# A change to a kernel

A Trainium2 kernel in Tile. Each change is traced through the code before it is run; then its result is given, and at the end why.

## The inputs

The reference program's inputs, by name, type and shape:

~~~text
L0_attn_hidden_states: float32 [2, 1024, 256]
L0_attn_Wqkv_w: float32 [4096, 256]
L0_attn_Wqkv_b: float32 [4096]
L0_attn_lambda_q1: float32 [128]
L0_attn_lambda_k1: float32 [128]
L0_attn_lambda_q2: float32 [128]
L0_attn_lambda_k2: float32 [128]
L0_attn_subln_w: float32 [256]
L0_attn_out_w: float32 [256, 2048]
L0_attn_out_b: float32 [256]
L0_ffn_W1: float32 [1024, 256]
L0_ffn_W2: float32 [256, 1024]
L0_ffn_W3: float32 [1024, 256]
L1_attn_Wq: float32 [256, 256]
L1_attn_bq: float32 [256]
L1_attn_Wk: float32 [256, 256]
L1_attn_bk: float32 [256]
L1_attn_Wv: float32 [256, 256]
L1_attn_bv: float32 [256]
L1_attn_Wo: float32 [256, 256]
L1_attn_bo: float32 [256]
L1_ffn_w12: float32 [8, 256, 256]
L1_ffn_w3: float32 [8, 256, 128]
L1_ffn_router_w: float32 [8, 256]
L1_ffn_expert_bias: float32 [8]
L1_ffn_sw1: float32 [1024, 256]
L1_ffn_sw2: float32 [1024, 256]
L1_ffn_sw3: float32 [256, 1024]
~~~

## The kernel

This version passes the check below. Parts that the changes do not touch are left out, as marked.

~~~python
import math
from collections import deque
from contextlib import ExitStack
from functools import partial
import concourse.bass as bass
import concourse.tile as tile
from concourse import mybir
from concourse.masks import make_identity
from concourse._compat import with_exitstack
F32 = mybir.dt.float32
F32R = mybir.dt.float32r
U32 = mybir.dt.uint32
BF16 = mybir.dt.bfloat16
AF = mybir.ActivationFunctionType
ALU = mybir.AluOpType
AX = mybir.AxisListType
PSUM = bass.MemoryType.PSUM
P = 128
B, S, D = 2, 1024, 256
NT = B * S
NCH = NT // P
NB = NT // 512
CB = S // P
EPS = 1e-5
NEG = -1.0e30
G = 4
HD = 128
LAMBDA_INIT = 0.8 - 0.6 * math.exp(-0.3 * 1)
QSCALE = HD ** -0.5
FF = 1024
NF = FF // P
NH, DH = 16, 16
NTL = 2
RD = 4 * DH
RS = 126
RM = RS + 2
HQ = 4
E = 8
NS = 2 * NT // P + E - 1
def spread(main, *others):
    n = len(main)
    done = [0] * len(others)
    for i, step in enumerate(main):
        step()
        for j, o in enumerate(others):
            want = (i + 1) * len(o) // n
            while done[j] < want:
                o[done[j]]()
                done[j] += 1
@with_exitstack
def block_kernel(ctx: ExitStack, tc: tile.TileContext, t: dict, out: bass.AP):
    nc = tc.nc
    const = ctx.enter_context(tc.tile_pool(name="const", bufs=1))
    xpool = ctx.enter_context(tc.tile_pool(name="xpool", bufs=1))
    xtp = ctx.enter_context(tc.tile_pool(name="xtp", bufs=4))
    small = ctx.enter_context(tc.tile_pool(name="small", bufs=4))
    wf = ctx.enter_context(tc.tile_pool(name="wf", bufs=1))
    psum = {}
    def banks(stack, name, wide, tags):
        pool = stack.enter_context(tc.tile_pool(name=name, bufs=1, space=PSUM))
        psum.update(pool=pool, wide=wide, bank=(8 - 2 * wide) // len(tags))
        psum.update(tags=tags, next=0)
    def ps_wide(name):
        return psum["pool"].tile([P, 2, 512], F32, tag="s", name=name, bufs=psum["wide"])
    def ps_bank(name, tag=None):
        if tag is None:
            tag = psum["tags"][psum["next"] % len(psum["tags"])]
            psum["next"] += 1
        return psum["pool"].tile([P, 512], F32, tag=tag, name=name, bufs=psum["bank"])
    xs = [xpool.tile([P, D], F32, tag=f"x{c}", name=f"x{c}") for c in range(NCH)]
    def load_x(chunks):
        for c in chunks:
            nc.sync.dma_start(out=xs[c], in_=t["x"][c * P : (c + 1) * P, :])
    load_x(range(4))
    ctx.enter_context(tc.manual_schedule(engines={mybir.EngineType.PE}))
    ident = const.tile([P, P], F32, tag="ident", name="ident")
    make_identity(nc, ident)
    mask_qk = const.tile([P, P], F32, tag="mask_qk", name="mask_qk")
    nc.gpsimd.memset(mask_qk, 0.0)
    nc.gpsimd.affine_select(
        out=mask_qk, in_=mask_qk, compare_op=ALU.is_ge, fill=NEG, base=0,
        pattern=[[-1, P]], channel_multiplier=1,
    )
    mask_kq = const.tile([P, P], F32, tag="mask_kq", name="mask_kq")
    nc.gpsimd.memset(mask_kq, 0.0)
    nc.gpsimd.affine_select(
        out=mask_kq, in_=mask_kq, compare_op=ALU.is_ge, fill=NEG, base=0,
        pattern=[[1, P]], channel_multiplier=-1,
    )
    neg_half = const.tile([P, 2], F32, tag="neg_half", name="neg_half")
    nc.gpsimd.memset(neg_half, -0.5)
    def load(pool, shape, src, name, tag=None, bufs=None):
        w = pool.tile(shape, F32, tag=tag or name, name=name, bufs=bufs)
        nc.sync.dma_start(out=w, in_=src)
        return w
    def rsqrt(dst, src, scale, n):
        nc.gpsimd.tensor_scalar(dst, src, scale, EPS, ALU.mult, ALU.add)
        nc.gpsimd.tensor_tensor(dst, dst, neg_half[:, :n], ALU.pow)
    def layernorm(xc, dst=None):
        st = small.tile([P, 6], F32, tag="ln_st", name="ln_st")
        nc.vector.bn_stats(st, xc)
        mv = small.tile([P, 2], F32, tag="ln_mv", name="ln_mv")
        nc.vector.bn_aggr(mv, st)
        rs = small.tile([P, 1], F32, tag="ln_rs", name="ln_rs")
        rsqrt(rs, mv[:, 1:2], 1.0, 1)
        nc.vector.tensor_scalar(
            xc if dst is None else dst, xc, mv[:, 0:1], rs, ALU.subtract, ALU.mult
        )
    def transposed(blk):
        xt = xtp.tile([P, 2, 512], F32, tag="xt", name=f"xt{blk}")
        pt = ps_wide("pxt")
        for kc in range(2):
            for c in range(4):
                nc.tensor.transpose(
                    pt[:, kc, c * P : (c + 1) * P],
                    xs[blk * 4 + c][:, kc * P : (kc + 1) * P],
# ... lines 117 to 121 left out
    def project(dst, w, cols, xt):
        for kc in range(2):
            nc.tensor.matmul(
                dst, lhsT=w[:, kc, cols], rhs=xt[:, kc, :], start=kc == 0, stop=kc == 1
            )
    l0 = ExitStack()
    banks(l0, "ps0", 2, ["po", "m"])
    wgp = l0.enter_context(tc.tile_pool(name="wgp", bufs=2))
    l0c = l0.enter_context(tc.tile_pool(name="l0c", bufs=1))
    qkv = l0.enter_context(tc.tile_pool(name="qkv", bufs=2))
    wk = l0.enter_context(tc.tile_pool(name="wk", bufs=2))
    def load_group(g, queue=nc.sync):
        wg = wgp.tile([P, 2, 1024], F32, tag="wg", name=f"wg{g}")
        queue.dma_start(out=wg, in_=t["wqkv"][g])
        return wg
# ... lines 137 to 148 left out
    bqs = l0c.tile([P, 16], F32, tag="bqs", name="bqs")
    nc.vector.tensor_scalar(bqs, bqk[:, :16], QSCALE, None, ALU.mult)
    lprod = l0c.tile([P, 2, HD], F32, tag="lprod", name="lprod")
    nc.vector.tensor_tensor(lprod, lam4[:, 0:2, :], lam4[:, 2:4, :], ALU.mult)
    lsum = l0c.tile([P, 2], F32, tag="lsum", name="lsum")
    nc.vector.tensor_reduce(lsum, lprod, AX.X, ALU.add)
    lexp = l0c.tile([P, 2], F32, tag="lexp", name="lexp")
    nc.scalar.activation(lexp, lsum, AF.Exp)
    neglam = l0c.tile([P, 1], F32, tag="neglam", name="neglam")
# ... lines 158 to 167 left out
    def hadamard_w2():
        raw = qkv.tile([P, NF, D], F32, tag="w", name="w2raw")
        nc.sync.dma_start(out=raw, in_=t["w2"].rearrange("(c p) n -> p c n", p=P))
        tmp = qkv.tile([P, NF, D], F32, tag="w", name="w2tmp")
        dst = wf.tile([P, NF, D], F32, tag="wc", name="w2h")
        def step(f2):
            pw = ps_bank("pw2", "m")
            for i in range(2):
                nc.tensor.matmul(
                    pw[:, i * D : (i + 1) * D], lhsT=had, rhs=raw[:, 2 * f2 + i, :],
                    start=True, stop=True,
                )
            nc.scalar.copy(
                tmp[:, 2 * f2 : 2 * f2 + 2, :].rearrange("p c n -> p (c n)"), pw
            )
            if f2 == NF // 2 - 1:
                butterflies()
        def butterflies():
            src, to = tmp, dst
            for h in (1, 2, 4):
                sv = src.rearrange("p (a two h) n -> p a two (h n)", two=2, h=h)
                tv = to.rearrange("p (a two h) n -> p a two (h n)", two=2, h=h)
                nc.gpsimd.tensor_tensor(tv[:, :, 0], sv[:, :, 0], sv[:, :, 1], ALU.add)
                nc.gpsimd.tensor_tensor(tv[:, :, 1], sv[:, :, 0], sv[:, :, 1], ALU.subtract)
                src, to = to, src
        return dst, [partial(step, f2) for f2 in range(NF // 2)]
    def l0_block(g, b):
        blk = dict(g=g, b=b, q=[[None, None], [None, None]], k=[None, None], v=[None, None])
        def q_step(n, hh, m):
            if m == 0:
                blk["q"][n][hh] = qkv.tile(
                    [P, 2, 512], F32, tag=f"q{n}", name=f"q{g}{b}{n}{hh}", bufs=(4, 2)[n]
                )
            i = 2 * hh + m
            pq = ps_bank("pq", "m")
            project(pq, wgs[g], bass.ts(i, P), xts[2 * b + n])
            nc.scalar.activation(
                blk["q"][n][hh][:, m, :], pq, AF.Identity,
                bias=bqs[:, 4 * g + i : 4 * g + i + 1], scale=QSCALE,
            )
        def k_step(n, m):
            if m == 0:
                blk["k"][n] = qkv.tile([P, 2, 512], F32, tag=f"k{n}", name=f"k{g}{b}{n}", bufs=2 - n)
            pk = ps_bank("pk", "m")
            project(pk, wgs[g], bass.ds(512 + m * P, P), xts[2 * b + n])
            j = 16 + 2 * g + m
            nc.vector.tensor_scalar(
                blk["k"][n][:, m, :], pk, bqk[:, j : j + 1], None, ALU.add
            )
        def v_step(n, half):
            if half == 0:
                blk["v"][n] = qkv.tile([P, 4, D], F32, tag=f"v{n}", name=f"v{g}{b}{n}", bufs=2 - n)
            pv = ps_bank("pv", "m").rearrange("p (i n) -> p i n", i=2)
            for i in range(2):
                for kc in range(2):
                    nc.tensor.matmul(
                        pv[:, i, :], lhsT=xts[2 * b + n][:, kc, bass.ts(2 * half + i, P)],
                        rhs=wgs[g][:, kc, 768:1024], start=kc == 0, stop=kc == 1,
# ... lines 226 to 230 left out
        def half(n):
            return [
                partial(q_step, n, 0, 0), partial(k_step, n, 0), partial(q_step, n, 0, 1),
                partial(k_step, n, 1), partial(v_step, n, 0), partial(q_step, n, 1, 0),
                partial(q_step, n, 1, 1), partial(v_step, n, 1),
            ]
        blk["steps"] = [half(0), half(1)]
        return blk
    def l0_step(blk, qi, hh, pair):
# ... lines 240 to 243 left out
        ssum = small.tile([P, 2], F32, tag="ssum", name="ssum")
        def scores(m):
            sc = ps_wide("sc")
            scf = sc.rearrange("p a n -> p (a n)")
            for k0 in range(0, w, 512):
                k1 = min(k0 + 512, w)
                nc.tensor.matmul(
                    scf[:, k0:k1], lhsT=blk["q"][n][hh][:, m, bass.ts(qi % 4, P)],
                    rhs=blk["k"][k0 // 512][:, m, : k1 - k0], start=True, stop=True,
                )
            nc.vector.tensor_tensor(
                scf[:, w - P : w], scf[:, w - P : w], mask_qk, ALU.add
            )
            nm = small.tile([P, 1], F32, tag="nm", name="nm")
            nc.vector.tensor_reduce(nm, scf[:, :w], AX.X, ALU.max, negate=True)
            e = wk.tile([P, S], F32, tag=f"e{m}", name=f"e{m}", bufs=3 - m)
            nc.scalar.activation(
# ... lines 261 to 263 left out
            if m == 1:
                es = hold["e"]
                rr = small.tile([P, 2], F32, tag="rr", name="rr")
                nc.vector.reciprocal(rr, ssum)
                cf = small.tile([P, 1], F32, tag="cf", name="cf")
# ... lines 269 to 275 left out
        def turn(half):
# ... lines 277 to 280 left out
            if half == 0:
                hold["pT"] = wk.tile([P, S], F32, tag="pT", name="pT")
# ... lines 283 to 285 left out
            for i in range(i1):
                nc.tensor.transpose(pt[:, bass.ts(i, P)], p[:, bass.ts(k0 + i, P)], ident)
            if half == 0:
                nc.scalar.copy(pT[:, : i1 * P], pt[:, : i1 * P])
            else:
                nc.vector.tensor_copy(pT[:, 512 : 512 + i1 * P], pt[:, : i1 * P])
        def values():
            if hh == 0:
                pair["po"] = ps_bank("po", "po")
            po = pair["po"]
            for kc in range(qi + 1):
                nc.tensor.matmul(
                    po[:, hh * D : (hh + 1) * D], lhsT=hold["pT"][:, bass.ts(kc, P)],
                    rhs=blk["v"][kc // 4][:, kc % 4, :], start=kc == 0, stop=kc == qi,
                )
            if hh == 1:
                norm()
        def norm():
            po, r1 = pair["po"], pair["r1"]
            ss = small.tile([P, 2], F32, tag="ss", name="ss")
            sq = wk.tile([P, D], F32, tag="sq", name="sq", bufs=1)
# ... lines 307 to 311 left out
            rs = small.tile([P, 2], F32, tag="rs", name="rs")
            rsqrt(rs, ss, 1.0 / D, 2)
            nc.gpsimd.tensor_tensor(rs, rs, r1, ALU.mult)
            on = pair["on"] = wk.tile([P, 4, P], F32, tag="on", name="on")
# ... lines 316 to 321 left out
    def l0_out(blk, qi, pair):
        g, c = blk["g"], blk["b"] * CB + qi
        def turn():
            pt = ps_bank("pot", "m")
            for i in range(4):
                nc.tensor.transpose(pt[:, bass.ts(i, P)], pair["on"][:, i, :], ident)
            oT = pair["oT"] = wk.tile([P, 4, P], F32, tag="oT", name="oT")
            nc.scalar.copy(oT.rearrange("p c n -> p (c n)"), pt)
        def product():
            py = ps_bank("py", "m")
            for i in range(4):
                nc.tensor.matmul(
                    py[:, :D], lhsT=pair["oT"][:, i, :], rhs=outw[:, 4 * g + i, :],
                    start=i == 0, stop=i == 3,
                )
            nc.vector.tensor_tensor(xs[c], xs[c], py[:, :D], ALU.add)
            if g == G - 1:
                layernorm(xs[c])
        return turn, product
    def gated(sgs, hT, wa, cols_a, wb, cols_b, xt):
        def step(f):
            pg = ps_wide("pg")
            project(pg[:, 0, :], wa, cols_a(f), xt)
            project(pg[:, 1, :], wb, cols_b(f), xt)
            sg = sgs()
            nc.scalar.activation(sg, pg[:, 0, :], AF.Sigmoid)
            nc.vector.tensor_tensor(sg, sg, pg[:, 0, :], ALU.mult)
            nc.vector.tensor_tensor(hT(f), sg, pg[:, 1, :], ALU.mult)
        return [partial(step, f) for f in range(NF)]
    def f0_down(blk, hT):
        def step(c):
            po = ps_bank("pd")
            for f in range(NF):
                nc.tensor.matmul(
                    po[:, :D], lhsT=hT(f)[:, bass.ts(c, P)], rhs=w2h[:, f, :],
                    start=f == 0, stop=f == NF - 1,
                )
            xc = xs[4 * blk + c]
            nc.vector.tensor_tensor(xc, xc, po[:, :D], ALU.add)
            layernorm(xc)
        return [partial(step, c) for c in range(4)]
    blocks = [l0_block(g, b) for g in range(G) for b in range(B)]
    def turn_x(blk):
        xts[blk] = transposed(blk)
        for c in range(4 * blk, 4 * blk + 4):
            nc.gpsimd.tensor_tensor(xs[c], xs[c], outb, ALU.add)
# ... lines 368 to 370 left out
    turn_x(1)
    fill = deque()
    for i, blk in enumerate(blocks):
        fill.extend(blk["steps"][1])
        if i + 1 < len(blocks):
            fill.extend(blocks[i + 1]["steps"][0])
    flow = deque()
    outs = deque()
# ... lines 379 to 395 left out
            scores(1)
        values()
        if product:
            product()
        if ended:
            outs.append(ended)
    for i, blk in enumerate(blocks):
        g, b = blk["g"], blk["b"]
        if b == 0 and g + 1 < G:
            wgs.append(load_group(g + 1))
        if i == 0:
            w2h, hadamard = hadamard_w2()
        for qi in range(CB):
            if i == 0 and qi == 3:
                turn_x(2)
            if i == 0 and qi == 6:
                turn_x(3)
            pair = {"r1": small.tile([P, 2], F32, tag="r1", name="r1", bufs=6)}
            for hh in range(2):
                scores, turn, values = l0_step(blk, qi, hh, pair)
                if i == 1 and hadamard:
                    hadamard.pop(0)()
                l0_round(scores, fill)
                flow.append((turn, values, l0_out(blk, qi, pair) if hh else None))
    xt = transposed(0)
    h0 = [qkv.tile([P, NF // 2, 512], F32, tag="w", name=f"h0{i}") for i in range(2)]
    f0 = deque(
        gated(
            lambda: wk.tile([P, S], F32, tag="e1", name="sg")[:, :512],
            lambda f: h0[f // 4][:, f % 4, :], w1, lambda f: bass.ts(f, P),
            w3, lambda f: bass.ts(f, P), xt,
        )
    )
    while flow:
        l0_round(None, f0)
    flow.extend([(lambda half: None, lambda: None, None)] * 4)
    while outs:
        l0_round(None, f0)
    while f0:
        f0.popleft()()
    for step in f0_down(0, lambda f: h0[f // 4][:, f % 4, :]):
        step()
    l0.close()
    wl = ctx.enter_context(tc.tile_pool(name="wl", bufs=1))
    wq = load(wl, [P, 2, D], t["wq"].rearrange("(k p) f -> p k f", p=P), "wq")
    wkk = load(wl, [P, 2, D], t["wk"].rearrange("(k p) f -> p k f", p=P), "wkk")
    wv = load(wl, [P, 2, D], t["wv"].rearrange("(k p) f -> p k f", p=P), "wv")
    wo = load(wl, [P, 2, D], t["wo"].rearrange("(k p) f -> p k f", p=P), "wo")
    bq1 = load(wl, [P, NTL], t["bq1"], "bq1")
    bk1 = load(wl, [P, NTL], t["bk1"], "bk1")
    slope = load(wl, [P, 1], t["slope"], "slope")
    sgn = load(wl, [P, 2], t["sgn"], "sgn")
    bv1 = load(wl, [P, D], t["bv1"].partition_broadcast(P), "bv1")
    bo1 = load(wl, [P, D], t["bo1"].partition_broadcast(P), "bo1")
    wr = load(wl, [P, 2, E], t["wr"].rearrange("(k p) e -> p k e", p=P), "wr")
    be = load(wl, [P, E], t["be"].partition_broadcast(P), "be")
    big = ctx.enter_context(tc.tile_pool(name="big", bufs=1))
    def hidden(i):
        return big.tile([P, NF, 512], F32, tag=f"big{i % 3}", name="hidden")
    banks(ctx, "ps1", 3, ["po", "m"])
    rt = ctx.enter_context(tc.tile_pool(name="rt", bufs=1))
    chosen = rt.tile([P, 2, NCH, E], F32, tag="chosen", name="chosen")
    used = rt.tile([P, NCH, E], F32, tag="used", name="used")
    share = rt.tile([P, 2, NCH], F32, tag="share", name="share")
    slot = rt.tile([P, 2, NCH], U32, tag="slot", name="slot")
    wrow = rt.tile([P, NS], U32, tag="wrow", name="wrow")
    ones = rt.tile([P, P], F32, tag="ones", name="ones")
    nc.gpsimd.memset(ones, 1.0)
    earlier = rt.tile([P, P], F32, tag="earlier", name="earlier")
    nc.gpsimd.affine_select(
        out=earlier, in_=ones, compare_op=ALU.is_ge, fill=0.0, base=-1,
        pattern=[[1, P]], channel_multiplier=-1,
    )
    steps = rt.tile([P, NS], F32, tag="steps", name="steps")
    nc.gpsimd.iota(
        steps, pattern=[[P, NS]], base=0, channel_multiplier=0,
        allow_small_or_imprecise_dtypes=True,
    )
    lane = rt.tile([P, 1], F32, tag="lane", name="lane")
    nc.gpsimd.iota(
        lane, pattern=[[0, 1]], base=0, channel_multiplier=1,
        allow_small_or_imprecise_dtypes=True,
    )
    mid = ExitStack()
    l1c = mid.enter_context(tc.tile_pool(name="l1c", bufs=1))
    w1p = mid.enter_context(tc.tile_pool(name="w1p", bufs=2))
    identb = l1c.tile([P, P], BF16, tag="identb", name="identb")
    nc.vector.tensor_copy(identb, ident)
    maskb = l1c.tile([P, 2, P], BF16, tag="maskb", name="maskb")
    nc.vector.tensor_copy(maskb[:, 0, :], mask_qk)
    nc.vector.tensor_copy(maskb[:, 1, :], mask_kq)
    va = l1c.tile([P, CB, NH, 32], F32, tag="va", name="va")
    nc.gpsimd.memset(va, 0.0)
    nc.gpsimd.memset(va[:, :, :, DH : DH + 1], 1.0)
    al = l1c.tile([P, S], F32, tag="al", name="al")
    nc.gpsimd.iota(
        al, pattern=[[1, S]], base=-(S - 1), channel_multiplier=0,
        allow_small_or_imprecise_dtypes=True,
    )
    nc.gpsimd.tensor_scalar(al, al, slope, None, ALU.mult)
    alh = w1p.tile([P, S], F32R, tag="pe", name="alh", bufs=5)
    nc.scalar.activation(alh, al, AF.Identity, scale=sgn[:, 0:1])
    nc.gpsimd.tensor_scalar(al, al, sgn[:, 1:2], None, ALU.mult)
    nc.gpsimd.tensor_tensor(al.bitcast(F32R), al, alh.bitcast(F32), ALU.add)
    xg = tc.dram_tile([NS * P, D], F32, name="xg")
    yg = tc.dram_tile([NS * P, D], F32, name="yg")
    zero = l1c.tile([P, D], F32, tag="zero", name="zero")
    nc.gpsimd.memset(zero, 0.0)
    cleared = [
        nc.sync.dma_start(out=xg[j * P : (j + 1) * P, :], in_=zero) for j in range(NS)
    ]
    def temp(name):
        return w1p.tile([P, 2, 512], F32, tag="pe", name=name, bufs=5)
    def half_temp():
        return temp("sg")[:, 0, :]
    def f0_gated(blk, to):
        xt = transposed(blk)
        hT = hidden(blk - 1)
        to.append(lambda f: hT[:, f, :])
        return gated(
            half_temp, to[-1],
            w1, lambda f: bass.ts(f, P), w3, lambda f: bass.ts(f, P), xt,
        )
    def l1_begin(b, xt2):
        def turn(n):
            xt2.append(transposed(2 * b + n))
            for c in range(4 * n, 4 * n + 4):
                nc.gpsimd.tensor_tensor(xs[b * CB + c], xs[b * CB + c], bo1, ALU.add)
        return [partial(turn, n) for n in range(2)]
    NQ = NH // HQ
    def l1_values(xt2):
        def step(n):
            pv = ps_wide("pv1").rearrange("p a (b n) -> p (a b) n", b=2)
            for c in range(4):
                for kc in range(2):
                    nc.tensor.matmul(
                        pv[:, c, :], lhsT=xt2[n][:, kc, bass.ts(c, P)],
                        rhs=wv[:, kc, :], start=kc == 0, stop=kc == 1,
                    )
            for c in range(4):
                nc.vector.tensor_tensor(
                    va[:, 4 * n + c, :, :DH],
                    pv[:, c, :].rearrange("p (h e) -> p h e", e=DH),
                    bv1.rearrange("p (h e) -> p h e", e=DH),
                    ALU.add,
                )
        return [partial(step, n) for n in range(2)]
    def l1_project(tl, xt2, qk):
        def side(i, n):
            w, bias = ((wq, bq1), (wkk, bk1))[i]
            if n == 0:
                qk.append(w1p.tile([P, 2, S], F32R, tag=f"hl{i}", name=f"hl{i}", bufs=1))
            hi, lo = (qk[i][:, e, n * 512 : (n + 1) * 512] for e in range(2))
            pq = ps_bank("pq1", "m")
            project(pq, w, bass.ts(tl, P), xt2[n])
            nc.scalar.activation(hi, pq, AF.Identity, bias=bias[:, tl : tl + 1])
            nc.vector.scalar_tensor_tensor(
                lo, pq, bias[:, tl : tl + 1], hi.bitcast(F32), ALU.add, ALU.subtract
            )
        return [partial(side, i, n) for i in range(2) for n in range(2)]
    parts = [None] * 4
    def l1_parts(i):
        pool = big if i else l1c
        parts[i] = pool.tile([P, 2, 2, S], F32R, tag=f"big{i - 1}", name=f"qk{i}")
        for e in range(2):
            for r, v in ((RD, 1.0 - e), (RD + 32, 1.0 * e)):
                nc.gpsimd.memset(parts[i][r : r + 32, e, :, :].bitcast(F32), v)
    def l1_stack(u, qk):
        def pair(p):
            q, k = (a.bitcast(F32) for a in qk)
            to_ = parts[2 * (u % 2) + p].bitcast(F32)
            rows = []
            for j in range(2):
                n = HQ * (u % NQ) + 2 * p + j
                rows.append(slice(DH * (n % 8), DH * (n % 8) + DH))
                nc.sync.dma_start(out=to_[:32, 1, j, :], in_=k[rows[j]])
                nc.sync.dma_start(out=to_[RD : RD + 2, 1, j, :], in_=al[2 * n : 2 * n + 2])
            nc.gpsimd.tensor_copy(
                to_[32:64, 1, :, :].bitcast(F32R), to_[:32, 1, :, :].bitcast(F32R)
            )
            for j in range(2):
                for i in range(2):
                    nc.sync.dma_start(
                        out=to_[32 * i : 32 * i + 32, 0, j, :],
                        in_=q[rows[j], i : i + 1].to_broadcast([DH, 2, S]),
                    )
        return [partial(pair, p) for p in range(2)]
    def l1_maxima(u):
        mx = small.tile([P, CB, HQ], F32, tag="mx", name="mx", bufs=2)
        mp = small.tile([P, 2, 2, 2, 2, 4], F32, tag="mp", name="mp", bufs=2)
        def chunk(qi, k0, p, halves):
            w = (qi + 1) * P
            k1 = min(k0 + 512, w)
            sc = ps_wide("sm")
            st = parts[2 * (u % 2) + p]
            for j in range(2):
                nc.tensor.matmul(
                    sc[:, j, : k1 - k0], lhsT=st[:RS, 0, j, bass.ts(qi, P)],
                    rhs=st[:RS, 1, j, k0:k1], start=True, stop=k1 < w,
                )
                if k1 == w:
                    nc.tensor.matmul(
                        sc[:, j, k1 - k0 - P : k1 - k0], lhsT=identb, rhs=maskb[:, 0, :],
                        start=False, stop=True,
                    )
            to = mx[:, qi, 2 * p : 2 * p + 2]
            if w > 512:
                to = small.tile([P, 2], F32, tag=f"mx{k0}", name="mxp")
                halves.append(to)
            nc.vector.tensor_reduce(
                to.unsqueeze(2), sc[:, :, : k1 - k0], AX.X, ALU.max, negate=True
            )
            if len(halves) == 2:
                nc.vector.tensor_tensor(
                    mx[:, qi, 2 * p : 2 * p + 2], halves[0], halves[1], ALU.min
                )
        def split(p, half):
            m = mx[:, 4 * half : 4 * half + 4, 2 * p : 2 * p + 2].rearrange("p i h -> p h i")
            hi, lo = mp[:, p, half, :, 0, :], mp[:, p, half, :, 1, :]
            nc.vector.tensor_copy(hi.bitcast(F32R), m)
            nc.vector.tensor_tensor(lo, m, hi, ALU.subtract)
        def splits(p, halves):
            for half in halves:
                split(p, half)
        def turn(p, halves):
            n = 16 * len(halves)
            pm = ps_bank("pm", "m")
            nc.tensor.transpose(
                pm[:n, :P],
                mp[:, p, halves[-1] : halves[0] + 1].rearrange("p a h e i -> p (a h e i)"),
                ident,
            )
            mT = w1p.tile([32, P], F32, tag="mT", name="mT")
            nc.scalar.copy(mT[:n], pm[:n, :P])
            for half in halves:
                for j in range(2):
                    r = 16 * (half - halves[-1]) + 8 * j
                    nc.sync.dma_start(
                        out=parts[2 * (u % 2) + p][
                            RS:RM, 0, j, half * 512 : (half + 1) * 512
                        ].bitcast(F32),
                        in_=mT[r : r + 8, :],
                    )
        out = []
        for p, halves in (0, (1, 0)), (1, (1,)), (1, (0,)):
            steps = []
            for half in halves:
                for qi in range(4 * half, 4 * half + 4):
                    two = []
                    for k0 in reversed(range(0, (qi + 1) * P, 512)):
                        steps.append(partial(chunk, qi, k0, p, two))
            out.append((steps, partial(splits, p, halves), partial(turn, p, halves)))
        return out
    def l1_attend(u):
        hold = {}
        def scores(qb, kc, p, pes):
            q0 = max(kc * P, qb * 512)
            w = (qb + 1) * 512 - q0
            sc = ps_wide("sk")
            st = parts[2 * (u % 2) + p]
            for j in range(2):
                nc.tensor.matmul(
                    sc[:, j, :w], lhsT=st[:RM, 1, j, bass.ts(kc, P)],
                    rhs=st[:RM, 0, j, q0 : q0 + w], start=True, stop=kc < 4 * qb,
                )
                if kc >= 4 * qb:
                    nc.tensor.matmul(
                        sc[:, j, :P], lhsT=identb, rhs=maskb[:, 1, :], start=False, stop=True
                    )
            pe = temp("pe")
            nc.scalar.activation(pe[:, :, :w], sc[:, :, :w], AF.Exp, scale=DH ** -0.5)
            pes.append((w, pe))
        def values(qb, kc, pes):
            if kc == 0:
                hold["po"] = ps_bank("po1", "po")
            for h in range(HQ):
                w, pe = pes[h // 2]
                nc.tensor.matmul(
                    hold["po"][32 * h : 32 * h + 32, 512 - w :],
                    lhsT=va[:, kc, HQ * (u % NQ) + h, :], rhs=pe[:, h % 2, :w],
                    start=kc == 0, stop=kc == 4 * qb + 3,
                )
            if kc == 4 * qb + 3:
                if qb == 1:
                    hold["oT"] = w1p.tile([P, 2, 512], F32, tag="oT1", name="oT1", bufs=1)
                nc.scalar.copy(hold["oT"][:, qb, :], hold["po"])
                extra.append(partial(out, qb))
        def out(qb):
            pt = ps_bank("pt1", "m")
            for i in range(4):
                nc.tensor.transpose(
                    pt[:, bass.ts(i, P)], hold["oT"][:, qb, bass.ts(i, P)], ident
                )
            pv = pt.rearrange("p (a e) -> p a e", e=32)
            rd = small.tile([P, 16, 1], F32, tag="rd", name="rd")
            nc.vector.reciprocal(rd, pv[:, :, DH : DH + 1])
            c0 = HQ * (u % NQ) * DH
            for i in range(4):
                nc.vector.tensor_tensor(
                    osb[:, 4 * qb + i, c0 : c0 + 64].rearrange("p (j e) -> p j e", e=DH),
                    pv[:, 4 * i : 4 * i + 4, :DH],
                    rd[:, 4 * i : 4 * i + 4, :].to_broadcast([P, 4, DH]),
                    ALU.mult,
                )
        groups = []
        for qb in (1, 0):
            for kc in range(4 * qb + 4):
                pes = []
                groups.append(
                    (partial(scores, qb, kc, 0, pes), partial(scores, qb, kc, 1, pes),
                     partial(values, qb, kc, pes))
                )
        return groups
    def l1_out(b):
        hold = {}
        def turn(n):
            pt = ps_wide("pto").rearrange("p a n -> p (a n)")
            for i in range(4):
                for kc in range(2):
                    nc.tensor.transpose(
                        pt[:, (2 * i + kc) * P : (2 * i + kc + 1) * P],
                        osb[:, 4 * n + i, bass.ts(kc, P)], ident,
                    )
            to = temp("aT").rearrange("p a n -> p (a n)")
            hold["aT"] = to.rearrange("p (i c n) -> p i c n", i=4, c=2)
            nc.scalar.copy(to[:, :512], pt[:, :512])
            nc.vector.tensor_copy(to[:, 512:], pt[:, 512:])
        def product(n):
            py = ps_wide("py1").rearrange("p a (b n) -> p (a b) n", b=2)
            for i in range(4):
                for kc in range(2):
                    nc.tensor.matmul(
                        py[:, i, :], lhsT=hold["aT"][:, i, kc, :], rhs=wo[:, kc, :],
                        start=kc == 0, stop=kc == 1,
                    )
            for i in range(4):
                xc = xs[b * CB + 4 * n + i]
                nc.vector.tensor_tensor(xc, xc, py[:, i, :], ALU.add)
                layernorm(xc)
        return [partial(f, n) for n in (1, 0) for f in (turn, product)]
    NU = B * NQ
    xt2 = [[], []]
    qk = [[] for _ in range(NU // 2)]
    hs = [None]
    for blk in range(1, NB):
        main = f0_gated(blk, hs)
        beside = []
        if blk > 1:
            beside.append(f0_down(blk - 1, hs[blk - 1]))
        if blk > 1:
            l1_parts(blk - 2)
        if blk == 3:
            beside.append(
                l1_begin(0, xt2[0]) + l1_project(0, xt2[0], qk[0])
                + l1_stack(0, qk[0])
            )
        spread(main, *beside)
    sw1 = load(wf, [P, 2, FF], t["sw1"].rearrange("(k p) f -> p k f", p=P), "sw1", tag="wa")
    sw2 = load(wf, [P, 2, FF], t["sw2"].rearrange("(k p) f -> p k f", p=P), "sw2", tag="wb")
    l1_parts(2)
    (sma, splita, turna), (smb, splitb, turnb), (smc, splitc, turnc) = l1_maxima(0)
    spread(
        f0_down(NB - 1, hs[NB - 1]), l1_values(xt2[0]),
        sma + [splita] + smb[:2] + [turna] + smb[2:] + [splitb] + smc[:2] + [turnb]
        + smc[2:] + [splitc],
    )
    l1_parts(3)
    osb = wf.tile([P, CB, D], F32, tag="wc", name="osb")
    extra = deque([turnc])
    late = None
    rank = const.tile([P, 4, E], F32, tag="rank", name="rank")
    nc.gpsimd.iota(
        rank, pattern=[[0, 4], [-1, E]], base=E, channel_multiplier=0,
        allow_small_or_imprecise_dtypes=True,
    )
    def route(blk, xt):
        def tl(name, n=E):
            return small.tile([P, 4, n], F32, tag="rt_" + name, name="rt_" + name, bufs=2)
        def wide(a):
            return a.to_broadcast([P, 4, E])
        pr = ps_bank("pr", "m")
        prv = pr[:, : 4 * E].rearrange("p (c e) -> p c e", e=E)
        for c in range(4):
            for kc in range(2):
                nc.tensor.matmul(
                    prv[:, c, :], lhsT=xt[:, kc, bass.ts(c, P)], rhs=wr[:, kc, :],
                    start=kc == 0, stop=kc == 1,
                )
        sc = tl("sc")
        nc.scalar.activation(sc, prv, AF.Sigmoid)
        sel = tl("sel")
        nc.vector.tensor_tensor(
            sel, sc, be.unsqueeze(1).to_broadcast([P, 4, E]), ALU.add
        )
        picked = []
        for i in range(2):
            mx = tl(f"mx{i}", 1)
            nc.vector.tensor_reduce(mx, sel, AX.X, ALU.max)
            cand = tl(f"cand{i}")
            nc.vector.tensor_tensor(cand, sel, wide(mx), ALU.is_equal)
            nc.vector.tensor_tensor(cand, cand, rank, ALU.mult)
            first = tl(f"first{i}", 1)
            nc.vector.tensor_reduce(first, cand, AX.X, ALU.max)
            oh = tl(f"oh{i}")
            nc.vector.tensor_tensor(oh, cand, wide(first), ALU.is_equal)
            nc.vector.tensor_copy(chosen[:, i, 4 * blk : 4 * blk + 4, :], oh)
            picked.append(oh)
            if i == 0:
                nc.vector.scalar_tensor_tensor(
                    sel, oh, -3.0e38, sel, ALU.mult, ALU.add
                )
        comb = tl("comb")
        nc.vector.tensor_tensor(comb, picked[0], picked[1], ALU.add)
        nc.vector.tensor_copy(used[:, 4 * blk : 4 * blk + 4, :], comb)
        nc.vector.tensor_tensor(comb, comb, sc, ALU.mult)
        tot = tl("tot", 1)
        nc.vector.tensor_reduce(tot, comb, AX.X, ALU.add)
        nc.vector.tensor_scalar(tot, tot, 1e-9, None, ALU.add)
        nc.vector.reciprocal(tot, tot)
        nc.vector.tensor_tensor(comb, comb, wide(tot), ALU.mult)
        for i in range(2):
            part = tl(f"part{i}")
            nc.vector.tensor_tensor(part, picked[i], comb, ALU.mult)
            nc.vector.tensor_reduce(
                share[:, i, 4 * blk : 4 * blk + 4].unsqueeze(2), part, AX.X, ALU.add
            )
    def prefix(wp, name, src, n, inner):
        cur = wp.tile([P, n, inner], F32, tag=name + "0", name=name, bufs=1)
        nc.vector.memset(cur[:, 0, :], 0.0)
        nc.vector.tensor_copy(cur[:, 1:, :], src[:, : n - 1, :])
        k = 1
        while k < n:
            nxt = wp.tile([P, n, inner], F32, tag=f"{name}{k}", name=name, bufs=1)
            nc.vector.tensor_copy(nxt[:, :k, :], cur[:, :k, :])
            nc.vector.tensor_tensor(nxt[:, k:, :], cur[:, k:, :], cur[:, : n - k, :], ALU.add)
            cur, k = nxt, 2 * k
        return cur
    def places_of_tokens(wp):
        before = prefix(wp, "cum", used, NCH, E)
        mine = wp.tile([P, E, 1], F32, tag="mine", name="mine", bufs=1)
        nc.vector.tensor_reduce(mine, used.rearrange("p c e -> p e c"), AX.X, ALU.add)
        pp = ps_bank("pp", "m")
        flat = lambda a: a.rearrange("p c e -> p (c e)")
        nc.tensor.matmul(pp[:, :P], lhsT=earlier, rhs=flat(used), start=True, stop=False)
        nc.tensor.matmul(pp[:, :P], lhsT=ones, rhs=flat(before), start=False, stop=True)
        nc.tensor.matmul(pp[:, P : P + E], lhsT=ones, rhs=flat(mine), start=True, stop=True)
        more = wp.tile([P, E, NCH], F32, tag="more", name="more", bufs=1)
        nc.vector.tensor_tensor(
            more, pp[:, P : P + E].unsqueeze(2).to_broadcast([P, E, NCH]),
            steps[:, :NCH].unsqueeze(1).to_broadcast([P, E, NCH]), ALU.is_gt,
        )
        tiles = wp.tile([P, E, 1], F32, tag="tiles", name="tiles", bufs=1)
        nc.vector.tensor_reduce(tiles, more, AX.X, ALU.add)
        first = prefix(wp, "first", tiles, E, 1)
        end = wp.tile([P, E, 1], F32, tag="end", name="end", bufs=1)
        nc.vector.tensor_tensor(end, first, tiles, ALU.add)
        nc.vector.tensor_scalar(end, end, float(P), None, ALU.mult)
        nc.vector.tensor_scalar(first, first, float(P), None, ALU.mult)
        place = wp.tile([P, NCH, E], F32, tag="place", name="place", bufs=1)
        nc.vector.tensor_tensor(
            place, pp[:, :P].rearrange("p (c e) -> p c e", e=E),
            flat(first).unsqueeze(1).to_broadcast([P, NCH, E]), ALU.add,
        )
        for i in range(2):
            at = wp.tile([P, NCH, E], F32, tag=f"at{i}", name=f"at{i}", bufs=1)
            nc.vector.tensor_tensor(at, chosen[:, i], place, ALU.mult)
            sum_ = wp.tile([P, NCH, 1], F32, tag=f"sum{i}", name=f"sum{i}", bufs=1)
            nc.vector.tensor_reduce(sum_, at, AX.X, ALU.add)
            nc.vector.tensor_copy(slot[:, i, :], sum_.rearrange("p c o -> p (c o)"))
        past = wp.tile([P, NS, E], F32, tag="past", name="past", bufs=1)
        nc.vector.tensor_tensor(
            past, flat(end).unsqueeze(1).to_broadcast([P, NS, E]),
            steps.unsqueeze(2).to_broadcast([P, NS, E]), ALU.is_le,
        )
        who = wp.tile([P, NS, 1], F32, tag="who", name="who", bufs=1)
# ... lines 871 to 875 left out
    def f1_turn(blk):
        f1[blk]["xt"] = transposed(blk)
    def f1_route(blk):
        route(blk, f1[blk]["xt"])
    def f1_shared(sgs, blk):
        hS = hidden(blk)
        f1[blk]["s"] = hS
        return gated(
            sgs, lambda f: hS[:, f, :], sw1, lambda f: bass.ts(f, P), sw2,
            lambda f: bass.ts(f, P), f1[blk]["xt"],
        )
# ... lines 887 to 960 left out
    wp = ctx.enter_context(tc.tile_pool(name="f1p", bufs=3))
    acc = [wp.tile([P, D], F32, tag=f"acc{c}", name=f"acc{c}", bufs=1) for c in range(NCH)]
    def f1_down(c):
        hS = f1[c // 4]["s"]
        po = ps_bank("pd1")
        for f in range(NF):
            nc.tensor.matmul(
                po[:, :D], lhsT=hS[:, f, bass.ts(c % 4, P)], rhs=sw3[:, f, :],
                start=f == 0, stop=f == NF - 1,
            )
        nc.vector.tensor_tensor(acc[c], xs[c], po[:, :D], ALU.add)
    def wait_for(inst, others):
        for o in others:
            tc.add_manual_dep(
                inst.ins, o.ins.name,
                mybir.DependencyInfo(mybir.DependencyClass.Sync, mybir.DependencyReason.DATA),
                reason="rows of the tiles",
            )
    sent = []
    def send():
        for c in range(NCH):
            for i in range(2):
                d = nc.gpsimd.indirect_dma_start(
                    out=xg[:, :],
                    out_offset=bass.IndirectOffsetOnAxis(ap=slot[:, i, c : c + 1], axis=0),
                    in_=xs[c], in_offset=None,
                )
                for o in sent:
                    tc.declare_no_dep(d.ins, o.ins, reason="other rows")
                wait_for(d, cleared)
                sent.append(d)
    def f1_expert(j):
        hold = {}
        def fetch():
            hold["w"] = wp.tile([P, 3 * D], F32, tag="we", name="we", bufs=6)
            nc.gpsimd.indirect_dma_start(
                out=hold["w"], out_offset=None, in_=t["we"],
                in_offset=bass.IndirectOffsetOnAxis(ap=wrow[:, j : j + 1], axis=0),
            )
            hold["x"] = wp.tile([P, D], F32, tag="xj", name="xj", bufs=6)
            d = nc.sync.dma_start(out=hold["x"], in_=xg[j * P : (j + 1) * P, :])
            wait_for(d, sent)
        def turn():
            pt = ps_wide("pxj")[:, 0, :]
            for kc in range(2):
                nc.tensor.transpose(pt[:, bass.ts(kc, P)], hold["x"][:, bass.ts(kc, P)], ident)
            hold["xT"] = wp.tile([P, D], F32, tag="xjT", name="xjT")
            nc.scalar.copy(hold["xT"], pt[:, :D])
        def hidden():
            ph = ps_wide("ph")
            for kc in range(2):
                nc.tensor.matmul(
                    ph[:, 0, :D], lhsT=hold["xT"][:, bass.ts(kc, P)],
                    rhs=hold["w"][:, kc * D : (kc + 1) * D], start=kc == 0, stop=kc == 1,
                )
            h = wp.tile([P, P], F32, tag="hj", name="hj")
            nc.scalar.activation(h, ph[:, 0, :P], AF.Sigmoid)
            nc.vector.tensor_tensor(h, h, ph[:, 0, :P], ALU.mult)
            nc.vector.tensor_tensor(h, h, ph[:, 0, P:D], ALU.mult)
            hold["h"] = h
        def turn_hidden():
            pt = ps_bank("phj", "m")
            nc.tensor.transpose(pt[:, :P], hold["h"], ident)
            hold["hT"] = wp.tile([P, P], F32, tag="hjT", name="hjT")
            nc.vector.tensor_copy(hold["hT"], pt[:, :P])
        def product():
            py = ps_bank("pyj", "po")
            nc.tensor.matmul(
                py[:, :D], lhsT=hold["hT"], rhs=hold["w"][:, 2 * D :], start=True, stop=True
            )
            y = wp.tile([P, D], F32, tag="yj", name="yj")
            nc.scalar.copy(y, py[:, :D])
            nc.sync.dma_start(out=yg[j * P : (j + 1) * P, :], in_=y)
        return fetch, turn, hidden, turn_hidden, product
    ys = [[] for _ in range(NCH)]
    def f1_gather(c):
        for i in range(2):
            g = wp.tile([P, D], F32, tag="yt", name="yt", bufs=12)
            nc.gpsimd.indirect_dma_start(
                out=g, out_offset=None, in_=yg[:, :],
                in_offset=bass.IndirectOffsetOnAxis(ap=slot[:, i, c : c + 1], axis=0),
            )
            ys[c].append(g)
    eps = const.tile([P, 1], F32, tag="eps", name="eps")
    nc.gpsimd.memset(eps, EPS)
    def f1_join(c):
        hold = {}
        def first():
            for i in range(2):
                nc.vector.scalar_tensor_tensor(
                    acc[c], ys[c][i], share[:, i, c : c + 1], acc[c], ALU.mult, ALU.add
                )
            st = small.tile([P, 6], F32, tag="ln_st", name="ln_st")
            nc.vector.bn_stats(st, acc[c])
            mv = hold["mv"] = small.tile([P, 2], F32, tag="ln_mv", name="ln_mv")
            nc.vector.bn_aggr(mv, st)
            rs = hold["rs"] = small.tile([P, 1], F32, tag="ln_rs", name="ln_rs")
            nc.scalar.activation(rs, mv[:, 1:2], AF.Sqrt, bias=eps)
        def second():
            mv, rs = hold["mv"], hold["rs"]
            nc.vector.reciprocal(rs, rs)
            y = wp.tile([P, D], F32, tag="y", name="y")
            nc.vector.tensor_scalar(y, acc[c], mv[:, 0:1], rs, ALU.subtract, ALU.mult)
            nc.sync.dma_start(out=out[c * P : (c + 1) * P, :], in_=y)
# ... lines 1065 to 1073 left out
    sgs = lambda: wp.tile([P, 512], F32, tag="sg", name="sg")
# ... lines 1075 to 1079 left out
    def tile_step(j):
        if j + 4 < NS:
            experts[j + 4][0]()
        for k in range(4):
            if 0 <= j - k < NS:
                experts[j - k][k + 1]()
    spread([partial(tile_step, j) for j in range(NS + 3)], shared[4:])
    order = [4, 5, 6, 7, 0, 8, 9, 10, 1, 11, 12, 13, 2, 14, 15, 3]
    AHEAD = 5
# ... lines 1089 to 1104 left out
def _arrays(i):
# ... lines 1106 to 1138 left out
    d = {
# ... lines 1140 to 1143 left out
        "lam": np.stack(
            [a["L0_attn_lambda_" + n] for n in ("q1", "q2", "k1", "k2")]
        ),
        "outw": a["L0_attn_out_w"].T,
# ... lines 1148 to 1171 left out
def kernel(**inputs):
    import concourse.bacc as _bacc
    import concourse.tile as _tile
    from concourse.bass_utils import run_bass_kernel_spmd as _run
    nc = _bacc.Bacc("TRN2", target_bir_lowering=False, num_devices=1)
    arrays, args = {}, {}
    for name, a in _arrays(inputs).items():
        arrays[f"in_{name}_dram"] = a
        args[name] = nc.dram_tensor(
            f"in_{name}_dram", a.shape, mybir.dt.from_np(a.dtype), kind="ExternalInput"
        ).ap()
    out = nc.dram_tensor("out_dram", (NT, D), F32, kind="ExternalOutput").ap()
# ... lines 1184 to 1188 left out
~~~

## The check

Each version is built for the chip and then run in the instruction-level simulator with its race detector on. The run must end, and the outputs must be finite and agree with the reference within bounds. A version can fail by a data race, a semaphore race, a deadlock, NaN or inf, wrong values, a read of memory that it has not written, or a refusal by the build. The simulator fills memory that was never written with NaN and refuses most reads of bytes that still belong to an earlier tile. Tile gives a tile its slot at its first write; tiles of one tag take their slots in the order in which the code first writes them, while other ready work may be reordered; a deadlock over slots is found when the kernel is built.

## Change 1, to the kernel above

~~~diff
--- before.py
+++ after.py
@@ -656,14 +656,15 @@
             for j in range(2):
                 nc.tensor.matmul(
                     sc[:, j, :w], lhsT=st[:RM, 1, j, bass.ts(kc, P)],
-                    rhs=st[:RM, 0, j, q0 : q0 + w], start=True, stop=kc < 4 * qb,
-                )
-                if kc >= 4 * qb:
-                    nc.tensor.matmul(
-                        sc[:, j, :P], lhsT=identb, rhs=maskb[:, 1, :], start=False, stop=True
-                    )
+                    rhs=st[:RM, 0, j, q0 : q0 + w], start=True, stop=True,
+                )
             pe = temp("pe")
             nc.scalar.activation(pe[:, :, :w], sc[:, :, :w], AF.Exp, scale=DH ** -0.5)
+            if kc >= 4 * qb:
+                nc.gpsimd.affine_select(
+                    out=pe[:, :, :P], in_=pe[:, :, :P], pattern=[[0, 2], [1, P]],
+                    compare_op=ALU.is_ge, fill=0.0, base=0, channel_multiplier=-1,
+                )
             pes.append((w, pe))
         def values(qb, kc, pes):
             if kc == 0:
~~~

### Trace

1. The diff, in order.
 - Hunk line A: the `rhs=st[:RM, 0, j, q0 : q0 + w]` matmul in `l1_attend` `scores` gets `stop=True` always.
 - Line B: the second matmul, `lhsT=identb, rhs=maskb[:, 1, :]`, is removed (PSUM tag `"s"`, tile `sk`).
 - Line C: a `nc.gpsimd.affine_select` in place on `pe[:, :, :P]` (SBUF, tag `"pe"`, 5 slots) after the Exp, for `kc >= 4 * qb`. No tag, shape or semaphore is added.

2. Line A. Does each group still start and end correctly? `sc[:, j, :w]` is one 512-column fp32 bank per `j`. `start=True` overwrites it and nothing else accumulates there, so one matmul is the whole group. The Exp reads `sc[:, :, :w]`, exactly what both matmuls write. For qb=1, kc=0: q0=512, w=512. For kc=4: q0=512, w=512. For kc=7: q0=896, w=128. For qb=0, kc=3: q0=384, w=128. All columns read are written.

3. Line B. No manual wait belongs to the removed matmul. `identb` and `maskb[:, 0, :]` are still read by `chunk` in `l1_maxima`; `maskb[:, 1, :]` becomes a write nobody reads in the printed lines, which is harmless.

4. Line C, legality. `pe` is an SBUF fp32 tile [128, 2, 512], so GpSimd may touch it; the Trainium skill's PSUM page forbids that engine PSUM only. The view is [128, 2, 128] and the pattern `[[0, 2], [1, P]]` has the same 2×128 counts. w is never below 128, so every element selected was written by the Exp.

5. Line C, direction. Is the triangle the right way round? Partition is key k, column is query q. The value is q − k, kept when at least 0, the same formula as `mask_kq` with `pattern=[[1, P]]`, `channel_multiplier=-1`. For kc >= 4·qb, q0 = kc·128, so the first 128 columns are the diagonal block for both heads j. At kc=4, kc=5 and kc=7 this holds. A removed entry becomes 0.0, which is what the exponential of a −1e30 score gave. The denominator comes from the ones column in `va`, multiplied by the same `pe`, so it agrees.

6. Line C, order. Tile tracks Exp write, GpSimd read and write, then the `values` matmul read of `pe[:, h % 2, :w]`, all on one tile. The select works in place, each element on its own partition, so no core reads another core's partitions. The slot of `pe` is released after `values`, with one accessor more in between; the select depends only on the Exp, and adds no slot, so no slot cycle is formed.

7. What does Exp now see in the masked triangle? Before, those scores were near −1e30. Now they are raw. Rows `RS:RM` add the negated maximum, and that maximum was taken in `chunk` with `maskb[:, 0, :]` applied, so over causal keys only. It does not bound future keys.

8. Size of the excess. `al` is an iota with `[[1, S]]`, base −1023, times `slope`, and is added on the key side with ones on the query side. For a positive slope the bias rises with k, so a future key gains slope·(k − q), at most 127 steps inside the diagonal block. The slope values and `sgn` lie in `_arrays`, which is left out. Exp scale is `DH ** -0.5` = 0.25. Fp32 exponentials overflow above about 88.7; 127 steps reach that when the effective slope is about 0.70 per key. The usual ALiBi rule for 16 heads has 2^−0.5 = 0.707 as its steepest slope, giving 89.8 at distance 127 and 89.1 at 126, plus or minus the q·k difference.

9. Does inf reach an output? The select replaces precisely the k > q entries, so an inf there becomes 0.0 before `values` reads it, provided it selects rather than multiplies. The output would stay finite. The intermediate `pe` would still hold inf when Exp writes it, in a few corner entries of each diagonal block of the steepest head.

10. Weighing. Step 5 makes the result algebraically equal, and steps 2 to 6 close structure, order and legality. Steps 7 to 9 leave one fault: Exp runs on unbounded future scores and, with standard slopes, overflows to inf on the way. The slopes are unseen, and so is whether an inf that is later overwritten is refused. The forecast is an inf at the Exp, with a pass as the close alternative if it is tolerated.

Verdict before the run: it produces NaN or inf (chance of passing: 45 in 100).

### Result

The version produced NaN or inf.

~~~text
NonfiniteError: dt.float32@sk_8311_set:[[1024, 128], [1, 1024]]_acted has 2 nonfinite elements, 0.00152587890625%
~~~

## Trying a fix

Steps 7 to 9 found it. `sk` is the score tile, 128 by 1024 means `w` is 512, so `kc == 4 * qb`; 2 of 131072 elements is the printed 0.00152587890625%. The Exp needs bounded scores; a minimum on the diagonal columns keeps the select in place.

~~~diff
--- before.py
+++ after.py
@@ -659,4 +659,6 @@
                     rhs=st[:RM, 0, j, q0 : q0 + w], start=True, stop=True,
                 )
+            if kc >= 4 * qb:
+                nc.vector.tensor_scalar(sc[:, :, :P], sc[:, :, :P], 64.0, None, ALU.min)
             pe = temp("pe")
             nc.scalar.activation(pe[:, :, :w], sc[:, :, :w], AF.Exp, scale=DH ** -0.5)
~~~

Scores of allowed keys are at most about 0, because the maximum is already subtracted, so a bound of 64.0 changes none of them. Future keys reach at most exp(16), and the select then writes 0.0 over them. VectorE writes fp32 PSUM in place between the matmuls and the Exp, which Tile orders on one tile. No slot is added. A fault in the select that the early stop hid remains a small risk. Chance of passing: 90 in 100.

The patched version passed the check.

The run confirms that a ceiling on the diagonal scores removes the overflow with the select still in place; it was not run on a chip. One inference in the try lacks a step: "so `kc == 4 * qb`" does not follow from a `w` of 512, which also holds at qb=1 for kc 0 to 3. The conclusion still stands, because in those blocks every key comes before every query, so the subtracted maximum bounds its score. The patch cures the fault and keeps the mask matmul out; it adds one VectorE instruction between the matmuls and the Exp where `kc >= 4 * qb`.

## Why change 1 failed

The deciding rule comes from the message and the code: an inf in an activation's result counts, even where a later instruction overwrites it. Before the change, the matmul with `maskb[:, 1, :]` put `NEG` on future keys ahead of the Exp, so their missing bound did no harm. On a chip the select would likely overwrite the infs, but no printed line settles how it treats them, so harm is unclear (not run).

The trace in hindsight. Steps 7 to 9 decided it. Their arithmetic holds: 88.7 / 127 is 0.698, and 0.7071 × 127 and × 126 are 89.8 and 89.1.

Step 8 rested on a guess, the usual slope rule, because `_arrays` is left out. Step 9's overflow in "each diagonal block" was likewise unproven; the result shows it in one reported tile. The result settles step 10's doubt: an inf from the Exp that a later instruction would overwrite still fails. The patched version shows that the select itself, closed in steps 4 to 6, passes once the scores are bounded.

To carry over. When a mask moves from before an exponential to after it, check whether the raw scores of the masked entries, less the subtracted maximum, can overflow, because the exponential now takes them unmasked and an inf in its result fails this check.
